# A change to a kernel

A Trainium2 kernel in raw Bass. Each change is traced through the code before it is run; then its result is given, and at the end why.

## The inputs

From the reference program:

~~~python
kernel_name = 'mk_xattn_ffn_d2_seqx_r4_82f186'
~~~

The reference program's inputs, by name, type and shape:

~~~text
x: float32 [4, 1024, 256]
ctx_1024: float32 [4, 77, 256]
mask_BxS2_ik0: int32 [4, 77]
L0_xattn_W_Q: float32 [256, 256]
L0_xattn_b_Q: float32 [256]
L0_xattn_W_K: float32 [256, 256]
L0_xattn_b_K: float32 [256]
L0_xattn_W_V: float32 [256, 256]
L0_xattn_b_V: float32 [256]
L0_xattn_W_O: float32 [256, 256]
L0_xattn_b_O: float32 [256]
L0_ffn_q_node_w: float32 [15, 256]
L0_ffn_q_node_b: float32 [15]
L0_ffn_q_w1: float32 [16, 256, 64]
L0_ffn_q_b1: float32 [16, 64]
L0_ffn_q_w2: float32 [16, 64, 256]
L0_ffn_q_b2: float32 [16, 256]
L0_ffn_k_node_w: float32 [15, 256]
L0_ffn_k_node_b: float32 [15]
L0_ffn_k_w1: float32 [16, 256, 64]
L0_ffn_k_b1: float32 [16, 64]
L0_ffn_k_w2: float32 [16, 64, 256]
L0_ffn_k_b2: float32 [16, 256]
L0_ffn_v_node_w: float32 [15, 256]
L0_ffn_v_node_b: float32 [15]
L0_ffn_v_w1: float32 [16, 256, 64]
L0_ffn_v_b1: float32 [16, 64]
L0_ffn_v_w2: float32 [16, 64, 256]
L0_ffn_v_b2: float32 [16, 256]
L1_xattn_q_w: float32 [256, 256]
L1_xattn_q_b: float32 [256]
L1_xattn_k_w: float32 [256, 256]
L1_xattn_k_b: float32 [256]
L1_xattn_v_w: float32 [256, 256]
L1_xattn_v_b: float32 [256]
L1_ffn_router_w: float32 [256, 8]
L1_ffn_router_b: float32 [8]
L1_ffn_w_c_fc: float32 [8, 256, 1024]
L1_ffn_b_c_fc: float32 [8, 1, 1024]
L1_ffn_w_gate: float32 [8, 256, 1024]
L1_ffn_b_gate: float32 [8, 1, 1024]
L1_ffn_w_c_proj: float32 [8, 1024, 256]
L1_ffn_b_c_proj: float32 [8, 1, 256]
~~~

## The kernel

This version passes the check below. Parts that the changes do not touch are left out, as marked.

~~~python
import concourse.bass as bass
from concourse import mybir
from contextlib import ExitStack
F32 = mybir.dt.float32
BF16 = mybir.dt.bfloat16
I32 = mybir.dt.int32
U32 = mybir.dt.uint32
ALU = mybir.AluOpType
ACT = mybir.ActivationFunctionType
AX = mybir.AxisListType
P = 128
B, SEQ, D = 4, 1024, 256
NT = B * SEQ // P
TPB = SEQ // P
GT = 4
DC = D // P
HEADS, DK, CTX = 16, 16, 77
HH = HEADS // 2
# ... lines 19 to 23 left out
STEPS = 2 * TPB
DRAIN = 6
LEAVES, DEPTH, LEAF_W = 16, 4, 64
NODES = LEAVES - 1
NODES3, LEAVES3 = 3 * NODES, 3 * LEAVES
# ... lines 29 to 37 left out
EXPERTS, TOPK = 8, 2
CAP = int(1.2 * TOPK * SEQ // EXPERTS)
SLOTS = B * CAP
ROW_TRASH = EXPERTS * SLOTS
# ... lines 42 to 46 left out
class Link:
    def __init__(self, eng, sem):
        self.eng, self.sem, self.base, self.n = eng, sem, 0, 0
    def restart(self, base):
        self.base, self.n = base, 0
    def count(self, ins):
        self.n += 1
        ins.then_inc(self.sem, 1)
    def wait(self):
        self.eng.wait_ge(self.sem, self.base + self.n)
    def __call__(self, ins):
        self.count(ins)
        self.wait()
def xattn_ffn_kernel(nc, x_in, ctx_in, mask_in, xa, ffn, moe, out):
    es = ExitStack()
    with es:
        def sb(name, shape, dt=F32, scope=es):
            return scope.enter_context(nc.sbuf_tensor(name, shape, dt))
        def pb(name, shape, dt=F32, scope=es):
            return scope.enter_context(nc.psum_tensor(name, shape, dt))
        def sem(name):
            return es.enter_context(nc.semaphore(name))
        x = sb("x", [P, NT, D])
        ident = sb("ident", [P, P])
# ... lines 71 to 77 stand in the diff
        kb["c"] = sb("kb_c", [P, B, DC, HH, CTX])
        vb["c"] = sb("vb_c", [CTX, B, HEADS, VW])
        neg = sb("neg", [P, B, CTX], BF16)
# ... lines 81 to 86 left out
        zq = sb("zq", [P, NT, D])
        nodew = sb("nodew", [P, DC, NODES3])
        nodeb = sb("nodeb", [P, NODES3])
        bits = sb("bits", [P, TPB * NODES3])
        path = [sb(f"path{l}", [P, TPB * 3, 2 ** (l + 1)]) for l in range(DEPTH - 1)]
        onehot = sb("onehot", [P, NT, LEAVES3], BF16)
        before = sb("before", [P, NT + 1, LEAVES3], BF16)
        tri = sb("tri", [P, P], BF16)
        ones_bf = sb("ones_bf", [P, P], BF16)
        ones_row = sb("ones_row", [P, LEAVES])
# ... lines 97 to 103 stand in the diff
        rowf = sb("rowf", [P, 3, TPB])
        row_i = sb("row_i", [P, 3, NT], U32)
        leaff = sb("leaff", [1, 3, SET_TILES])
        leaf_i = sb("leaf_i", [1, 3 * SET_TILES], I32)
        routerw = sb("routerw", [P, DC, EXPERTS])
        routerb = sb("routerb", [P, EXPERTS])
        logit = sb("logit", [P, NT, EXPERTS])
        best = sb("best", [P, NT, 8])
# ... lines 112 to 125 stand in the diff
        slots_out = nc.dram_tensor("slots_out", [EXPERTS * SLOTS, D], F32, kind="Internal").ap()
        with ExitStack() as r1:
            kb["a"] = sb("kb_a", [P, B, DC, HH, CTX], scope=r1)
# ... lines 129 to 137 left out
            sa = {
# ... lines 139 to 182 left out
        zT_of = {"b": zT, "d": dead[:, 4096:4096 + 2 * DC * P].rearrange("p (u c t) -> p u c t", u=2, c=DC)}
        yg = dead[:, YS * D:(YS + GS * TOPK) * D].rearrange("p (u k d) -> p u k d", u=GS, k=TOPK)
        st = zq[:].rearrange("p t d -> p (t d)").rearrange("p (a m w) -> p a m w", a=2, m=HID // P)
        psS = pb("psS", [P, 2, 2, 512])
        psT = pb("psT", [P, 2, 512])
        psO = pb("psO", [P, 512])
        psM = pb("psM", [P, 512])
        s_x0 = sem("x_batch0_loaded")
        s_ctx, s_x, s_w, s_mask = sem("ctx_loaded"), sem("x_loaded"), sem("weights_loaded"), sem("mask_loaded")
        s_ident, s_const, s_hs = sem("ident_ready"), sem("consts_ready"), sem("headsel_ready")
        s_poolc = sem("pool_chain")
        p_ctxT, p_ctxTc, p_k, p_kc, p_v, p_vc = (sem(n) for n in
            ("ctxT_done", "ctxT_copied", "k_done", "k_copied", "v_done", "v_copied"))
        s_kb = {L: sem(f"kb_ready_{L}") for L in "ac"}
        s_neg = sem("neg_ready")
        s_out = sem("out_stored")
        s_dve = sem("dve_chain")
        N_ = {}
        for L in "ac":
            for n in ("yT_done", "yT_copied", "q_done", "q_copied", "scores_done", "shifted", "exp_done",
                      "prT_done", "prT_copied", "pv_done", "o_ready", "oT_done", "oT_copied", "wo_done",
                      "y_ready", "x_biased", "x_updated", "chain"):
                N_[L, n] = sem(f"{L}_{n}")
        for L in "bd":
            for n in ("z_ready", "zT_done", "zT_copied", "node_done", "scores_used", "rank_done", "chain"):
                N_[L, n] = sem(f"{L}_{n}")
        for n in ("zT_done", "zT_copied", "w_copied", "h_done", "h_copied", "y_done", "y_copied"):
            N_["f", n] = sem(f"f_{n}")
        for n in ("tr_done", "tr_copied", "scores_done", "bias_ready", "exp_done", "pT_done", "pT_copied", "pv_done",
                  "x_updated", "chain"):
            N_["g", n] = sem(f"g_{n}")
# ... lines 214 to 219 stand in the diff
        s_xload = [sem(f"slots_loaded{q}") for q in range(2)]
        s_ostore = [sem(f"o_stored{u}") for u in range(YS)]
        s_yload = [sem(f"outputs_gathered{u}") for u in range(GS)]
        s_rows, s_leaf = sem("rows_ready"), sem("leaf_table_ready")
        s_scat = [sem(f"scattered{s}") for s in range(3)]
        s_qgath, s_kgath, s_vgath = sem("queries_gathered"), sem("keys_gathered"), sem("values_gathered")
        s_leafw = [sem(f"leaf_weights_loaded{s}") for s in range(3)]
        s_zload = [sem(f"tiles_loaded{g}") for g in range(FS // GB)]
        s_ystore = [sem(f"y_stored{g}") for g in range(FS // GB)]
# ... lines 229 to 235 left out
        def prep_loads_act(act):
# ... lines 237 to 243 left out
            act.dma_start(x[:, TPB:NT, :], x_v[:, TPB:NT, :]).then_inc(s_x, 16)
        N_W = 14
        def prep_pool(pool):
            ch = Link(pool, s_poolc)
            ch(nc.gpsimd.memset(ident[:], 0.0))
            nc.gpsimd.affine_select(out=ident[:], in_=ident[:], compare_op=ALU.not_equal, fill=1.0, base=0,
                                    pattern=[[-1, P]], channel_multiplier=1).then_inc(s_ident, 1)
            ch(nc.gpsimd.memset(headsel[:], 1.0 / DK ** 0.5))
            ch(nc.gpsimd.affine_select(out=headsel[:], in_=headsel[:], compare_op=ALU.is_ge, fill=0.0, base=0,
                                       pattern=[[-DK, HH]], channel_multiplier=1))
            nc.gpsimd.affine_select(out=headsel[:], in_=headsel[:], compare_op=ALU.is_ge, fill=0.0, base=DK - 1,
                                    pattern=[[DK, HH]], channel_multiplier=-1).then_inc(s_hs, 1)
# ... lines 256 to 261 left out
        def key_blocks(eng, e, L, copied):
            eng.wait_ge(p_kc, copied)
            for b in range(B):
                for j in range(DC):
                    e.tensor_tensor(
# ... lines 267 to 269 left out
                        op=ALU.mult).then_inc(s_kb[L], 1)
# ... lines 271 to 293 left out
        def prep_act(act):
            for c in range(DC):
                act.wait_ge(p_ctxT, c + 1)
                nc.scalar.copy(ctxT[:, c, :], psS[:, c, 0, 0:B * CTX]).then_inc(p_ctxTc, 1)
# ... lines 298 to 302 left out
        def prep_dve(dve):
            dve.wait_ge(s_mask, 16)
            nc.vector.tensor_scalar(neg[:].rearrange("p b s -> p (b s)"), mask_sb[:], 0, NEG,
                                    ALU.is_gt, ALU.mult).then_inc(s_neg, 1)
            dve.wait_ge(s_w, 16 * N_W)
            for n, (L, b) in enumerate((L, b) for L in "ac" for b in range(B)):
                dve.wait_ge(p_v, n + 1)
                nc.vector.tensor_tensor(
                    out=vb[L][:, b, :, 0:DK],
                    in0=psT[0:CTX, n % 2, 0:D].rearrange("p (h d) -> p h d", h=HEADS),
                    in1=bv_bc[L][:].rearrange("p (h d) -> p h d", h=HEADS), op=ALU.add).then_inc(p_vc, 1)
            dve.wait_ge(s_hs, 1)
            key_blocks(dve, nc.vector, "a", DC)
        def bodies(eng, step, chain=None, per=0):
            for k in range(STEPS):
                step(0, k, True, False)
            done = chain.base + chain.n if chain else 0
            with eng.Fori(1, B - 1) as b:
                if chain:
                    chain.restart(b * per + (done - per))
                for k in range(STEPS):
                    step(b, k, False, False)
                assert not chain or chain.n == per
            if chain:
                chain.restart(done + (B - 2) * per)
            for k in range(STEPS + DRAIN):
                step(B - 1, k, False, True)
# ... lines 330 to 336 left out
        def front_pe(pe, L, G, f, first=False):
# ... lines 338 to 353 left out
        def front_act(act, L, G, g2, f):
# ... lines 355 to 358 left out
            else:
                j, h = query_piece(f)
                act.wait_ge(N_[L, "q_done"], GT * G + (f - GT) + 1)
                nc.scalar.activation(sa["qT"][:, g2, j, h * 2 * P:(h + 1) * 2 * P], psM[:, 0:2 * P], ACT.Identity,
                                     bias=bq[L][:, j:j + 1]).then_inc(N_[L, "q_copied"], 1)
        def xattn_pe(pe, L):
            def step(b, k, first, last):
                n = STEPS * b + k
                drain = k >= STEPS
                if not drain:
                    g = k // 8
                    if k % 4 == 0:
                        pe.wait_ge(N_[L, "q_copied"], GT * (2 * b + g) + (2 if k % 8 == 0 else 4))
# ... lines 372 to 385 left out
                if out_tile:
# ... lines 387 to 389 left out
                    else:
                        pe.wait_ge(N_[L, "x_updated"], T)
# ... lines 392 to 404 left out
                if not (last and k >= 8):
                    if out_tile:
                        pe.wait_ge(N_[L, "oT_copied"], T + 1)
                    elif L == "a" and not (first and k < 7):
                        pe.wait_ge(N_[L, "x_updated"], TPB * b + (k - 7) // 2 + 1)
# ... lines 410 to 430 left out
            else:
                pe.wait_ge(N_["g", "tr_copied"], TPB + 2 * NT)
# ... lines 433 to 439 left out
        def xattn_act(act, L):
            def step(b, k, first, last):
# ... lines 442 to 459 left out
                    front_act(act, L, 2 * b + k // 8 + 1, (k // 8 + 1) % 2, k % 8)
            act.wait_ge(s_w, 16 * N_W)
# ... lines 462 to 473 stand in the diff
            ch.count(nc.vector.tensor_scalar(mean[:], mean[:], 0.5, None, ALU.mult))
            ch(nc.vector.tensor_tensor(out=t, in0=t, in1=t, op=ALU.mult))
            ch(nc.vector.scalar_tensor_tensor(v, t, D / 4.0, v, ALU.mult, ALU.add))
            ch(nc.vector.tensor_scalar(v, v, 1.0 / D, EPS, ALU.mult, ALU.add))
            ch(nc.vector.tensor_scalar(r.bitcast(I32), v.bitcast(I32), -0.5, float(0x5F3759DF), ALU.mult, ALU.add))
            for _ in range(3):
                ch(nc.vector.tensor_tensor(out=t, in0=r, in1=r, op=ALU.mult))
# ... lines 481 to 495 stand in the diff
                    par, tp, j = (k - 3) % 2, ((k - 3) // 2) % 2, (k - 3) % 2
                    dve.wait_ge(N_[L, "pv_done"], n - 2)
                    pv = psO[:, 0:HH * VW].rearrange("p (h d) -> p h d", h=HH)
                    ch(nc.vector.reciprocal(sa["rinv"][:, par, :], pv[:, :, DK]))
                    if j == 0 and not (first and k < 7):
                        dve.wait_ge(N_[L, "oT_done" if L == "a" else "x_updated"], TPB * b + (k - 3) // 2 - 1)
                    nc.vector.tensor_tensor(
                        out=sa["o"][:, tp, j * P:(j + 1) * P].rearrange("p (h d) -> p h d", h=HH),
                        in0=pv[:, :, 0:DK], in1=sa["rinv"][:, par, :].unsqueeze(2).broadcast_to([P, HH, DK]),
                        op=ALU.mult).then_inc(N_[L, "o_ready"], 1)
                if L == "a" and k % 2 == 1 and not (first and k < 7):
# ... lines 507 to 509 left out
                    nc.vector.tensor_tensor(out=x[:, T, :], in0=psM[:, 0:D], in1=x[:, T, :], op=ALU.add)\
                        .then_inc(N_[L, "x_updated"], 1)
                if k < STEPS:
# ... lines 513 to 518 left out
                    nc.vector.tensor_tensor(
                        out=sa["pr"][:, k % 2].rearrange("p (q h) s -> p q h s", q=2), in0=s,
                        in1=mx.unsqueeze(3).broadcast_to([P, 2, HQ, CTX]), op=ALU.subtract)\
                        .then_inc(N_[L, "shifted"], 1)
# ... lines 523 to 544 stand in the diff
                    pool.wait_ge(N_["a", "y_ready"], T + 1)
                    nc.gpsimd.tensor_tensor(out=x[:, T, :], in0=x[:, T, :], in1=bo_bc[:], op=ALU.add)\
                        .then_inc(N_["a", "x_biased"], 1)
            else:
                with pool.Fori(0, NT // 2) as t2:
                    for u in range(2):
                        pool.wait_ge(N_["c", "o_ready"], 4 * t2 + 2 * u + 2)
                        nc.gpsimd.tensor_tensor(out=x[:, 2 * t2 + u, :], in0=x[:, 2 * t2 + u, :],
                                                in1=sa["o"][:, u, :], op=ALU.add).then_inc(N_["c", "x_updated"], 1)
        def route_sync(sp):
            sp.dma_start(nodew[:], ffn["node_w"].rearrange("(c p) n -> p c n", p=P)).then_inc(s_node, 16)
            sp.dma_start(nodeb[:], ffn["node_b"].partition_broadcast(P)).then_inc(s_node, 16)
            sp.dma_start(routerw[:], moe["router_w"].rearrange("(c p) n -> p c n", p=P)).then_inc(s_node, 16)
            sp.dma_start(routerb[:], moe["router_b"].partition_broadcast(P)).then_inc(s_node, 16)
# ... lines 559 to 566 left out
        def consts_pool(pool, ch):
            nc.gpsimd.memset(zq[:, 0:ZR, :], 0.0).then_inc(s_zeros, 1)
            ch(nc.gpsimd.memset(tri[:], 1.0))
            ch(nc.gpsimd.affine_select(out=tri[:], in_=tri[:], compare_op=ALU.is_ge, fill=0.0, base=0,
                                       pattern=[[1, P]], channel_multiplier=-1))
            ch(nc.gpsimd.memset(ones_bf[:], 1.0))
            ch(nc.gpsimd.memset(before[:, 0, :], 0.0))
            ch(nc.gpsimd.memset(ones_row[:], 1.0))
            for s in range(3):
# ... lines 576 to 614 stand in the diff
                    T = TPB * b + k
                    act.wait_ge(N_[L, "zT_done"], T + 1)
                    if not (first and k < 2):
                        act.wait_ge(N_[L, "node_done"], T - 1)
                    nc.scalar.copy(zT_of[L][:, k % 2], psT[:, k % 2, 0:D].rearrange("p (c t) -> p c t", c=DC))\
                        .then_inc(N_[L, "zT_copied"], 1)
# ... lines 621 to 633 stand in the diff
            dve.wait_ge(s_zfill, N_ZFILL)
# ... lines 635 to 647 stand in the diff
                ch(nc.vector.tensor_scalar(p1[:, :, 1], bv[:, :, 0], 1.0, None, ALU.mult))
                for l in range(1, DEPTH):
                    w = 2 ** l
                    src = path[l - 1][:]
# ... lines 652 to 676 stand in the diff
            ch(nc.vector.tensor_copy(padded[:], cnt_i[:]))
            for s in range(3):
                r = slice(s * LEAVES, (s + 1) * LEAVES)
                ch(nc.vector.tensor_tensor_scan(incl[:, r], ones_row[:, 0:LEAVES], padded[:, r], 0.0, ALU.mult, ALU.add))
            ch(nc.vector.tensor_tensor(out=base[:], in0=incl[:], in1=padded[:], op=ALU.subtract))
            ch(nc.vector.tensor_scalar(base[:], base[:], -1.0, None, ALU.add))
            for b in range(B):
# ... lines 684 to 689 left out
                nc.vector.tensor_copy(row_i[:, :, b * TPB:(b + 1) * TPB], rowf[:]).then_inc(s_rows, 1)
            ch(nc.vector.tensor_tensor(
                out=ends[:], in0=incl[0:1].rearrange("p (s l) -> p s l", s=3).unsqueeze(2).broadcast_to([1, 3, SET_TILES, LEAVES]),
                in1=tile_row[:].unsqueeze(1).unsqueeze(3).broadcast_to([1, 3, SET_TILES, LEAVES]), op=ALU.is_le))
            ch(nc.vector.tensor_reduce(leaff[:], ends[:], AX.X, ALU.add))
            ch(nc.vector.tensor_scalar(leaff[:], leaff[:], float(LEAVES - 1), None, ALU.min))
# ... lines 696 to 702 stand in the diff
                o = psS[:, b // 2, b % 2, 0:TPB * LEAVES3]
                r = slice(b * TPB, (b + 1) * TPB)
                nc.tensor.matmul(o, tri[:], onehot[:, r, :].rearrange("p t m -> p (t m)"), start=True, stop=False)
                nc.tensor.matmul(o, ones_bf[:], before[:, r, :].rearrange("p t m -> p (t m)"), start=False, stop=True)\
                    .then_inc(N_["b", "rank_done"], 1)
# ... lines 708 to 716 stand in the diff
        def gather(pool, dst, s, T, done):
            nc.gpsimd.indirect_dma_start(
                out=dst, out_offset=None, in_=sorted_out[s][:, :],
                in_offset=bass.IndirectOffsetOnAxis(ap=row_i[:, s, T:T + 1], axis=0)).then_inc(done, 16)
        def gather_pool(pool):
            for s in range(3):
                pool.wait_ge(s_scat[s], 16 * NT)
# ... lines 724 to 761 left out
        def ffn_sync(sp):
# ... lines 763 to 769 left out
            sp.wait_ge(N_["a", "x_updated"], NT)
# ... lines 771 to 773 left out
            for s in range(3):
                sp.wait_ge(s_leafw[s], 32)
                sp.wait_ge(s_scat[s], 16 * NT)
# ... lines 777 to 800 left out
        def ffn_pe(pe):
            def step(it, u, first, last):
# ... lines 803 to 828 left out
        def ffn_act(act):
            def step(it, u, first, last):
# ... lines 831 to 847 left out
        def ffn_dve(dve):
            def step(it, u, first, last):
# ... lines 850 to 867 left out
        def sa_bodies(eng, step, chain=None, per=0):
# ... lines 869 to 881 left out
        def sa_pe(pe):
# ... lines 883 to 888 left out
            def step(b, k, first, last):
# ... lines 890 to 916 left out
                if k - 2 < TPB and not (first and k < 2):
                    pe.wait_ge(N_["g", "pT_copied"], 2 * (n - 2) + 2)
                    if not (first and k < 3):
                        pe.wait_ge(N_["g", "x_updated"], n - 2)
# ... lines 921 to 933 left out
        def sa_act(act):
            def copy_key(b, k, n):
                act.wait_ge(N_["g", "tr_done"], n)
                nc.scalar.copy(kTs[:, b % 2, :, k * P:(k + 1) * P],
                               psM[:, 0:D].rearrange("p (c t) -> p c t", c=DC)).then_inc(N_["g", "tr_copied"], 1)
# ... lines 939 to 942 left out
            def step(b, k, first, last):
# ... lines 944 to 967 left out
        def sa_dve(dve):
            ch = Link(dve, N_["g", "chain"])
            def step(b, k, first, last):
# ... lines 971 to 980 left out
                if k - 2 < TPB and not (first and k < 2):
                    T = TPB * b + k - 2
                    dve.wait_ge(N_["g", "pv_done"], n - 1)
                    ch(nc.vector.reciprocal(rsum[:, k % 2:k % 2 + 1], psum_exp[:, (k - 2) % 4:(k - 2) % 4 + 1]))
# ... lines 985 to 1066 stand in the diff
        HCH = HID // P
        def rows_of(i):
            return min(P, SLOTS - i * P)
# ... lines 1070 to 1074 left out
        def moe_sync(sp):
# ... lines 1076 to 1087 left out
            sp.wait_ge(N_["c", "x_updated"], NT)
            for q in range(2):
                load(q, q)
            sp.wait_ge(s_disp, 16 * TOPK * NT)
# ... lines 1092 to 1098 left out
        def moe_pe(pe):
# ... lines 1100 to 1125 left out
            def body(t, first, last):
                for q in range(2):
                    for blk, (c0, w) in enumerate(BLOCKS):
                        pos = q * NB + blk
                        par = pos % 2
                        if blk == 0:
                            pe.wait_ge(s_wload[q], 80 * (t + 1))
                        pe.wait_ge(N_["e", "xT_copied"], t * (2 * ROWT) + (q * ROWT + min(blk * 4 + 4, ROWT)))
                        for m_ in range(HCH):
                            n = (t * 2 * NB + pos) * HCH + m_
                            if not (first and pos == 0 and m_ < 2):
                                pe.wait_ge(N_["e", "gated"], n - 1)
                            for which, wt in enumerate((wc, wg)):
                                for c in range(DC):
                                    m = nc.tensor.matmul(psS[:, m_ % 2, which, 0:w], wt[:, q, c, m_ * P:(m_ + 1) * P],
                                                         xT[:, par, c, 0:w], start=(c == 0), stop=(c == DC - 1))
                                m.then_inc(N_["e", "hg_done"], 1)
                            if m_ == 1 and not (first and pos == 0):
                                pq, pblk = divmod(pos - 1, NB) if pos else (1, NB - 1)
                                outputs(t if pos else t - 1, pq, pblk, first)
                            if m_ == 4:
                                nq, nblk = divmod(pos + 1, NB)
                                if nq < 2:
                                    transposes(t, nq, nblk, first)
                                elif not last:
                                    transposes(t + 1, 0, 0, False)
                if last:
                    outputs(t, 1, NB - 1, False)
# ... lines 1154 to 1156 left out
        def moe_act(act):
# ... lines 1158 to 1169 left out
            def body(t, first, last):
                for q in range(2):
                    for blk, (c0, w) in enumerate(BLOCKS):
                        pos = q * NB + blk
                        for m_ in range(HCH):
                            n = (t * 2 * NB + pos) * HCH + m_
                            act.wait_ge(N_["e", "hg_done"], 2 * n + 1)
                            if not (first and pos == 0 and m_ < 2):
                                act.wait_ge(N_["e", "gated"], n - 1)
                            nc.scalar.activation(hb[:, m_ % 2, 0:w], psS[:, m_ % 2, 0, 0:w], ACT.Identity,
                                                 bias=bcg[:, q, m_:m_ + 1]).then_inc(N_["e", "h_ready"], 1)
                            if m_ == 0:
                                if pos or not first:
                                    silu(n - 1, (pos + 1) % 2, HCH - 1, BLOCKS[(pos - 1) % NB][1], first)
                            else:
                                if m_ == 1 and not (first and pos < 2):
                                    a, b_ = divmod(pos - 2, NB) if pos >= 2 else (1, pos - 2 + NB)
                                    tt = t if pos >= 2 else t - 1
                                    act.wait_ge(N_["e", "o_done"], tt * (2 * ROWT) + (a * ROWT + min(b_ * 4 + 4, ROWT)))
                                silu(n - 1, pos % 2, m_ - 1, w, first)
                            if m_ == 4:
                                nq, nblk = divmod(pos + 1, NB)
                                if nq < 2:
                                    copies(t, nq, nblk)
                                elif not last:
                                    copies(t + 1, 0, 0)
                if last:
                    silu(EP * 2 * NB * HCH - 1, 1, HCH - 1, BLOCKS[NB - 1][1], False)
            copies(0, 0, 0)
            turns(act, body)
        def moe_dve(dve):
            NB = len(BLOCKS)
            def outputs(t, q, blk, first):
                for i in range(blk * 4, min(blk * 4 + 4, ROWT)):
# ... lines 1204 to 1209 left out
                    nc.vector.tensor_tensor(out=yo[0:r, i % YS, :], in0=(psO, psM)[i % 2][0:r, 0:D], in1=bp[0:r, q, :],
                                            op=ALU.add).then_inc(N_["e", "o_copied"], 1)
            def body(t, first, last):
                for q in range(2):
                    for blk, (c0, w) in enumerate(BLOCKS):
                        pos = q * NB + blk
                        for m_ in range(HCH):
                            n = (t * 2 * NB + pos) * HCH + m_
                            dve.wait_ge(N_["e", "hg_done"], 2 * n + 2)
                            dve.wait_ge(N_["e", "h_ready"], n + 1)
                            if not (first and pos == 0 and m_ < 2):
                                dve.wait_ge(N_["e", "silu_done"], n - 1)
                            nc.vector.scalar_tensor_tensor(hg[:, m_ % 2, 0:w], psS[:, m_ % 2, 1, 0:w],
                                                           bcg[:, q, HCH + m_:HCH + m_ + 1], hb[:, m_ % 2, 0:w],
                                                           ALU.add, ALU.mult).then_inc(N_["e", "gated"], 1)
                            if m_ == 1 and not (first and pos == 0):
                                pq, pblk = divmod(pos - 1, NB) if pos else (1, NB - 1)
                                outputs(t if pos else t - 1, pq, pblk, first)
                if last:
                    outputs(t, 1, NB - 1, False)
            turns(dve, body)
            with dve.Fori(0, NT // GS) as g:
                for u in range(GS):
# ... lines 1233 to 1238 left out
                    nc.vector.scalar_tensor_tensor(x[:, T, :], yg[:, u, 1, :], prob[:, 1, bass.ds(T, 1)], x[:, T, :],
                                                   ALU.mult, ALU.add).then_inc(s_fin, 1)
        def moe_pool(pool):
# ... lines 1242 to 1247 left out
            for u in range(YS):
                pool.wait_ge(s_ostore[u], 16 * EXPERTS * ROWT // YS)
            for T in range(NT):
                if T >= GS:
                    pool.wait_ge(s_fin, T - GS + 1)
# ... lines 1253 to 1259 stand in the diff
                sp.wait_ge(s_fin, g * GS + GS)
                sp.dma_start(out_v[:, bass.ds(g * GS, GS), :], x[:, bass.ds(g * GS, GS), :]).then_inc(s_out, 16)
            sp.wait_ge(s_out, 16 * (NT // GS))
# ... lines 1263 to 1300 left out
            topk_dve(dve)
            moe_dve(dve)
        @block.tensor
# ... lines 1304 to 1316 stand in the diff
    import concourse.bacc as bacc
    from concourse.bass_utils import run_bass_kernel_spmd
    nc = bacc.Bacc("TRN2", target_bir_lowering=False, num_devices=1)
# ... lines 1320 to 1362 left out
~~~

## The check

Each version is built for the chip and then run in the instruction-level simulator with its race detector on. The run must end, and the outputs must be finite and agree with the reference within bounds. A version can fail by a data race, a semaphore race, a deadlock, NaN or inf, wrong values, a read of memory that it has not written, or a refusal by the build. The simulator fills memory that was never written with NaN and refuses most reads of bytes that still belong to an earlier tile.

## Change 1, to the kernel above

~~~diff
--- before.py
+++ after.py
@@ -71,7 +71,10 @@
         stat = sb("stat", [P, TPB, 6])
         mean = sb("mean", [P, TPB])
         rstd = sb("rstd", [P, TPB])
-        nw = sb("nw", [P, 2, TPB])
+        nw = sb("nw", [P, 2, NT])
+        stat_all = sb("stat_all", [P, NT, 6])
+        mean_all = sb("mean_all", [P, NT])
+        rstd_all = sb("rstd_all", [P, NT])
         x_v = x_in.rearrange("b (t p) d -> p (b t) d", p=P)
         out_v = out.rearrange("b (t p) d -> p (b t) d", p=P)
         kb, vb = {}, {}
@@ -97,7 +100,8 @@
         set_leaf0 = sb("set_leaf0", [1, 3, SET_TILES])
         tile_row = sb("tile_row", [1, SET_TILES])
         expert_id = sb("expert_id", [P, EXPERTS])
-        trash = sb("trash", [P, TOPK * TPB, B])
+        trash = sb("trash", [P, B, TOPK * TPB])
+        scan_on = sb("scan_on", [P, EXPERTS, TOPK * TPB])
         cnt_i = sb("cnt_i", [P, LEAVES3], I32)
         padded, incl, base = (sb(n, [P, LEAVES3]) for n in ("padded", "incl", "base"))
         rowt = sb("rowt", [P, TPB, LEAVES3])
@@ -112,14 +116,14 @@
         best_i = sb("best_i", [P, NT, 8], U32)
         choice = sb("choice", [P, NT, TOPK])
         prob = sb("prob", [P, TOPK, NT])
-        ohs = sb("ohs", [P, TOPK * TPB, B, EXPERTS], BF16)
-        ohb = sb("ohb", [P, TOPK * TPB, B, EXPERTS], BF16)
-        xrow = sb("xrow", [P, TOPK * TPB, B])
-        rankt = sb("rankt", [P, TOPK * TPB, B, EXPERTS])
-        rankf = sb("rankf", [P, TOPK * TPB, B])
-        read_i = sb("read_i", [P, TOPK * TPB, B], U32)
-        write_i = sb("write_i", [P, TOPK * TPB, B], U32)
-        batch0 = sb("batch0", [P, B])
+        ohs = sb("ohs", [P, B, EXPERTS, TOPK * TPB], BF16)
+        ohb = sb("ohb", [P, B, EXPERTS, TOPK * TPB], BF16)
+        upto = sb("upto", [P, EXPERTS, TOPK * TPB])
+        xrow = sb("xrow", [P, TOPK * TPB])
+        rankt = sb("rankt", [P, EXPERTS, TOPK * TPB])
+        rankf = sb("rankf", [P, TOPK * TPB])
+        read_i = sb("read_i", [P, B, TOPK * TPB], U32)
+        write_i = sb("write_i", [P, B, TOPK * TPB], U32)
         sorted_in, sorted_out = ([nc.dram_tensor(f"sorted_{d}{s}", [SET_ROWS, D], F32, kind="Internal").ap()
                                   for s in range(3)] for d in ("in", "out"))
         slots_in = nc.dram_tensor("slots_in", [SLOT_ROWS, D], F32, kind="Internal").ap()
@@ -214,6 +218,7 @@
         s_node, s_zeros, s_zfill, s_tables = sem("node_loaded"), sem("zeros_ready"), sem("zero_filled"), sem("tables_ready")
         for n in ("xT_done", "xT_copied", "hg_done", "h_ready", "gated", "silu_done", "o_done", "o_copied"):
             N_["e", n] = sem(f"e_{n}")
+        s_before = sem("tiles_summed")
         s_ohs, s_xrank, s_gap, s_gexp, s_disp, s_half, s_fin = (sem(n) for n in (
             "onehots_ready", "slot_ranks_done", "gap_ready", "gap_exp_done", "dispatched", "first_added", "x_final"))
         s_wload = [sem(f"expert_loaded{q}") for q in range(2)]
@@ -462,12 +467,13 @@
             for f in range(8):
                 front_act(act, L, 0, 0, f)
             bodies(act, step)
-        def tile_stats(ch, T, i):
-            ch.count(nc.vector.bn_stats(stat[:, i, :], x[:, T, :]))
-        def batch_rstd(ch):
+        def tile_stats(ch, dst, T, i):
+            ch.count(nc.vector.bn_stats(dst[:, i, :], x[:, T, :]))
+        def tiles_rstd(ch, stat, mean, rstd):
             ch.wait()
             m_even, q_even, m_odd, q_odd = (stat[:, :, i] for i in (1, 2, 4, 5))
-            v, t, r = nw[:, 0], nw[:, 1], rstd[:]
+            n = stat.shape[1]
+            v, t, r = nw[:, 0, 0:n], nw[:, 1, 0:n], rstd[:]
             ch.count(nc.vector.tensor_tensor(out=mean[:], in0=m_even, in1=m_odd, op=ALU.add))
             ch.count(nc.vector.tensor_tensor(out=t, in0=m_even, in1=m_odd, op=ALU.subtract))
             ch(nc.vector.tensor_tensor(out=v, in0=q_even, in1=q_odd, op=ALU.add))
@@ -481,15 +487,16 @@
                 ch(nc.vector.scalar_tensor_tensor(t, t, -0.5, v, ALU.mult, ALU.mult))
                 ch(nc.vector.scalar_tensor_tensor(r, t, 1.5, r, ALU.add, ALU.mult))
         LN_CHAIN = TPB + 8 + 9
-        def normalise(dst, T, i):
-            return nc.vector.tensor_scalar(dst, x[:, T, :], mean[:, i:i + 1], rstd[:, i:i + 1], ALU.subtract, ALU.mult)
+        def normalise(dst, T, m, r):
+            return nc.vector.tensor_scalar(dst, x[:, T, :], m, r, ALU.subtract, ALU.mult)
         def xattn_dve(dve, L):
             ch = Link(dve, N_[L, "chain"])
             def norm_tile(b, g, i):
                 T = GT * (2 * b + g) + i
                 if not (isinstance(b, int) and b == 0 and g == 0 and i < 2):
                     dve.wait_ge(N_[L, "yT_done"], T - 1)
-                normalise(sa["y"][:, i % 2, :], T, GT * (g % 2) + i).then_inc(N_[L, "y_ready"], 1)
+                i8 = GT * (g % 2) + i
+                normalise(sa["y"][:, i % 2, :], T, mean[:, i8:i8 + 1], rstd[:, i8:i8 + 1]).then_inc(N_[L, "y_ready"], 1)
             def step(b, k, first, last):
                 n = STEPS * b + k
                 if 3 <= k + (0 if first else 3) and k - 3 < STEPS:
@@ -523,22 +530,27 @@
                 if k < TPB and not last:
                     if L == "a" and k == 0:
                         dve.wait_ge(s_x, 16)
-                    tile_stats(ch, TPB * (b + 1) + k, k)
+                    tile_stats(ch, stat, TPB * (b + 1) + k, k)
                 if k == TPB - 1 and not last:
-                    batch_rstd(ch)
+                    tiles_rstd(ch, stat, mean, rstd)
                 if (k + 1) % 8 < GT and not (last and k + 1 >= 8):
                     norm_tile(b, (k + 1) // 8 + 1, (k + 1) % 8)
+                if k % 2 == 1 and not (first and k < 7):
+                    T = TPB * b + (k - 7) // 2
+                    dve.wait_ge(N_[L, "x_updated"], T + 1)
+                    tile_stats(ch, stat_all, T, T)
             if L == "a":
                 dve.wait_ge(s_x0, 16)
             else:
                 dve.wait_ge(N_["g", "x_updated"], NT)
             for T in range(TPB):
-                tile_stats(ch, T, T)
-            batch_rstd(ch)
+                tile_stats(ch, stat, T, T)
+            tiles_rstd(ch, stat, mean, rstd)
             for i in range(GT):
                 norm_tile(0, 0, i)
             norm_tile(0, 1, 0)
-            bodies(dve, step, ch, per=2 * STEPS + LN_CHAIN)
+            bodies(dve, step, ch, per=2 * STEPS + TPB + LN_CHAIN)
+            ch.wait()
         def xattn_pool(pool, L):
             if L == "a":
                 with pool.Fori(0, NT) as T:
@@ -576,39 +588,42 @@
                 ch(nc.gpsimd.memset(set_leaf0[:, s, :], float(s % 2 * LEAVES)))
             ch(nc.gpsimd.iota(tile_row[:], pattern=[[P, SET_TILES]], base=0, channel_multiplier=0,
                               allow_small_or_imprecise_dtypes=True))
-            ch(nc.gpsimd.iota(batch0[:], pattern=[[CAP, B]], base=0, channel_multiplier=0,
-                              allow_small_or_imprecise_dtypes=True))
+            ch(nc.gpsimd.memset(scan_on[:], 1.0))
+            ch(nc.gpsimd.memset(scan_on[:, :, 0:1], 0.0))
             ch(nc.gpsimd.iota(expert_id[:], pattern=[[1, EXPERTS]], base=0, channel_multiplier=0,
                               allow_small_or_imprecise_dtypes=True))
-            nc.gpsimd.iota(trash[:], pattern=[[P * B, TOPK * TPB], [P, B]], base=ROW_TRASH, channel_multiplier=1,
+            nc.gpsimd.iota(trash[:], pattern=[[P * TOPK * TPB, B], [P, TOPK * TPB]], base=ROW_TRASH, channel_multiplier=1,
                            allow_small_or_imprecise_dtypes=True).then_inc(s_tables, 1)
         def transposed_z(pe, L, T, k):
             for c in range(DC):
                 m = nc.tensor.transpose(psT[:, k % 2, c * P:(c + 1) * P], zq[:, T, c * P:(c + 1) * P], ident[:])
             m.then_inc(N_[L, "zT_done"], 1)
-        def route_pe(pe, L, w, width, wait_w):
-            wait_w(pe)
-            def scores(b, k, first):
+        def score_bank(b):
+            return (psO, psM)[b % 2]
+        def route_pe(pe, L, w, width, after):
+            def scores(b, k):
                 T = TPB * b + k
                 pe.wait_ge(N_[L, "zT_copied"], T + 1)
-                if k == 0 and not first:
-                    pe.wait_ge(N_[L, "scores_used"], b)
+                if k == 0 and b >= 2:
+                    pe.wait_ge(N_[L, "scores_used"], b - 1)
                 for c in range(DC):
-                    m = nc.tensor.matmul(psO[:, k * width:(k + 1) * width], zT_of[L][:, k % 2, c, :], w[:, c, :],
+                    m = nc.tensor.matmul(score_bank(b)[:, k * width:(k + 1) * width], zT_of[L][:, k % 2, c, :], w[:, c, :],
                                          start=(c == 0), stop=(c == DC - 1))
                 m.then_inc(N_[L, "node_done"], 1)
-            def body(b, first):
+            pe.wait_ge(s_node, 64)
+            for b in range(B):
                 for k in range(TPB):
                     T = TPB * b + k
                     pe.wait_ge(N_[L, "z_ready"], T + 1)
-                    if not (first and k < 2):
+                    if T >= 2:
                         pe.wait_ge(N_[L, "zT_copied"], T - 1)
                     transposed_z(pe, L, T, k)
                     if k:
-                        scores(b, k - 1, first)
-                scores(b, TPB - 1, first)
-            for b in range(B):
-                body(b, b == 0)
+                        scores(b, k - 1)
+                scores(b, TPB - 1)
+                if b:
+                    after(b - 1)
+            after(B - 1)
         def route_act(act, L):
             def body(b, first):
                 for k in range(TPB):
@@ -621,13 +636,16 @@
             body(0, True)
             with act.Fori(1, B) as b:
                 body(b, False)
-        def route_norm(dve, ch, L, b):
-            for k in range(TPB):
-                tile_stats(ch, TPB * b + k, k)
-            batch_rstd(ch)
-            for k in range(TPB):
-                normalise(zq[:, TPB * b + k, :], TPB * b + k, k).then_inc(N_[L, "z_ready"], 1)
-        TREE_CHAIN = LN_CHAIN + 1 + 2 + 2 * (DEPTH - 1) + TPB - 1
+        def route_norm(L, b):
+            for T in range(TPB * b, TPB * (b + 1)):
+                normalise(zq[:, T, :], T, mean_all[:, T:T + 1], rstd_all[:, T:T + 1]).then_inc(N_[L, "z_ready"], 1)
+        def route_dve(ch, L, batch):
+            tiles_rstd(ch, stat_all, mean_all, rstd_all)
+            route_norm(L, 0)
+            for b in range(B):
+                if b + 1 < B:
+                    route_norm(L, b + 1)
+                batch(b)
         def tree_dve(dve):
             ch = Link(dve, N_["b", "chain"])
             dve.wait_ge(s_node, 64)
@@ -635,13 +653,14 @@
             dve.wait_ge(N_["a", "x_updated"], NT)
             dve.wait_ge(s_tables, 1)
             ch(nc.vector.tensor_scalar(nodeb[:], nodeb[:], -1.0, None, ALU.mult))
-            def body(b, first):
-                route_norm(dve, ch, "b", b)
+            def batch(b):
                 dve.wait_ge(N_["b", "node_done"], TPB * (b + 1))
-                ch(nc.vector.tensor_tensor(
+                i = nc.vector.tensor_tensor(
                     out=bits[:].rearrange("p (t n) -> p t n", t=TPB),
-                    in0=psO[:, 0:TPB * NODES3].rearrange("p (t n) -> p t n", t=TPB),
-                    in1=nodeb[:].unsqueeze(1).broadcast_to([P, TPB, NODES3]), op=ALU.is_ge))
+                    in0=score_bank(b)[:, 0:TPB * NODES3].rearrange("p (t n) -> p t n", t=TPB),
+                    in1=nodeb[:].unsqueeze(1).broadcast_to([P, TPB, NODES3]), op=ALU.is_ge)
+                i.then_inc(N_["b", "scores_used"], 1)
+                dve.wait_ge(N_["b", "scores_used"], b + 1)
                 bv = bits[:].rearrange("p (m n) -> p m n", n=NODES)
                 p1 = path[0][:]
                 ch.count(nc.vector.tensor_scalar(p1[:, :, 0], bv[:, :, 0], -1.0, 1.0, ALU.mult, ALU.add))
@@ -652,25 +671,14 @@
                     if l < DEPTH - 1:
                         dst = path[l][:].rearrange("p m (w two) -> p m w two", two=2)
                     else:
-                        dst = onehot[:, bass.ds(b * TPB, TPB), :].rearrange("p t (m w two) -> p (t m) w two", m=3, two=2)
+                        dst = onehot[:, b * TPB:(b + 1) * TPB, :].rearrange("p t (m w two) -> p (t m) w two", m=3, two=2)
                     ch(nc.vector.tensor_tensor(out=dst[:, :, :, 1], in0=src, in1=bv[:, :, w - 1:2 * w - 1], op=ALU.mult))
                     ch(nc.vector.tensor_tensor(out=dst[:, :, :, 0], in0=src, in1=dst[:, :, :, 1], op=ALU.subtract))
-                if not first:
-                    dve.wait_ge(N_["b", "scores_used"], b)
-                for k in range(TPB):
-                    T = TPB * b + k
+                for T in range(TPB * b, TPB * (b + 1)):
                     i = nc.vector.tensor_tensor(out=before[:, T + 1, :], in0=before[:, T, :], in1=onehot[:, T, :], op=ALU.add)
-                    if k < TPB - 1:
-                        ch(i)
-                    else:
-                        i.then_inc(N_["b", "scores_used"], 1)
-            ch.restart(1)
-            body(0, True)
-            with dve.Fori(1, B) as b:
-                ch.restart(b * TREE_CHAIN + 1)
-                body(b, False)
-                assert ch.n == TREE_CHAIN, ch.n
-            ch.restart(B * TREE_CHAIN + 1)
+                    i.then_inc(s_before, 1)
+                    dve.wait_ge(s_before, T + 1)
+            route_dve(ch, "b", batch)
             dve.wait_ge(N_["b", "rank_done"], 1)
             ch(nc.vector.tensor_scalar(cnt_i[:], psO[:, 0:LEAVES3], float(P - 1), None, ALU.add))
             ch(nc.vector.tensor_scalar(cnt_i[:], cnt_i[:], 7, 7, ALU.arith_shift_right, ALU.logical_shift_left))
@@ -696,7 +704,7 @@
             nc.vector.tensor_tensor(out=leaf_i[:].rearrange("p (s t) -> p s t", s=3), in0=leaff[:],
                                     in1=set_leaf0[:], op=ALU.add).then_inc(s_leaf, 1)
         def rank_pe(pe):
-            pe.wait_ge(N_["b", "scores_used"], B)
+            pe.wait_ge(s_before, NT)
             nc.tensor.matmul(psO[:, 0:LEAVES3], ones_bf[:], before[:, NT, :], start=True, stop=True)\
                 .then_inc(N_["b", "rank_done"], 1)
             for b in range(B):
@@ -708,9 +716,10 @@
         def scatter_pool(pool):
             pool.wait_ge(s_zfill, N_ZFILL)
             pool.wait_ge(N_["b", "z_ready"], NT)
-            pool.wait_ge(s_rows, B)
             for s in range(3):
                 for T in range(NT):
+                    if s == 0 and T % TPB == 0:
+                        pool.wait_ge(s_rows, T // TPB + 1)
                     nc.gpsimd.indirect_dma_start(
                         out=sorted_in[s][:, :], out_offset=bass.IndirectOffsetOnAxis(ap=row_i[:, s, T:T + 1], axis=0),
                         in_=zq[:, T, :], in_offset=None).then_inc(s_scat[s], 16)
@@ -985,82 +994,74 @@
                     nc.vector.scalar_tensor_tensor(x[:, T, :], psO[:, 0:D], rsum[:, k % 2:k % 2 + 1], x[:, T, :],
                                                    ALU.mult, ALU.add).then_inc(N_["g", "x_updated"], 1)
             sa_bodies(dve, step, ch, per=2 * TPB)
-        def topk_pe(pe):
-            pe.wait_ge(s_ohs, 1)
-            nc.tensor.matmul(psS[:, 0, 0, :], tri[:], ohs[:].rearrange("p q b e -> p (q b e)"), start=True, stop=False)
-            nc.tensor.matmul(psS[:, 0, 0, :], ones_bf[:], ohb[:].rearrange("p q b e -> p (q b e)"), start=False, stop=True)\
+        def topk_pe(pe, b):
+            pe.wait_ge(s_ohs, b + 1)
+            o = psS[:, b // 2, b % 2, 0:EXPERTS * TOPK * TPB]
+            nc.tensor.matmul(o, tri[:], ohs[:, b].rearrange("p e q -> p (e q)"), start=True, stop=False)
+            nc.tensor.matmul(o, ones_bf[:], ohb[:, b].rearrange("p e q -> p (e q)"), start=False, stop=True)\
                 .then_inc(s_xrank, 1)
         def topk_act(act):
-            act.wait_ge(s_gap, 1)
+            act.wait_ge(s_gap, B)
             nc.scalar.activation(prob[:, 1, :], prob[:, 1, :], ACT.Exp).then_inc(s_gexp, 1)
         def topk_dve(dve):
             ch = Link(dve, N_["d", "chain"])
             dve.wait_ge(N_["c", "x_updated"], NT)
             dve.wait_ge(s_node, 16 * 4)
-            def body(b):
-                route_norm(dve, ch, "d", b)
+            def batch(b):
+                tiles = slice(TPB * b, TPB * (b + 1))
                 dve.wait_ge(N_["d", "node_done"], TPB * (b + 1))
                 nc.vector.tensor_tensor(
-                    out=logit[:, bass.ds(b * TPB, TPB), :],
-                    in0=psO[:, 0:TPB * EXPERTS].rearrange("p (t e) -> p t e", t=TPB),
+                    out=logit[:, tiles, :],
+                    in0=score_bank(b)[:, 0:TPB * EXPERTS].rearrange("p (t e) -> p t e", t=TPB),
                     in1=routerb[:].unsqueeze(1).broadcast_to([P, TPB, EXPERTS]), op=ALU.add)\
                     .then_inc(N_["d", "scores_used"], 1)
-            with dve.Fori(0, B) as b:
-                ch.restart(b * LN_CHAIN)
-                body(b)
-                assert ch.n == LN_CHAIN
-            ch.restart(B * LN_CHAIN)
-            dve.wait_ge(N_["d", "scores_used"], B)
-            for T in range(NT):
-                ch.count(nc.vector.max(best[:, T, :], logit[:, T, :]))
-            ch.wait()
-            for T in range(NT):
-                ch.count(nc.vector.max_index(best_i[:, T, :], best[:, T, :], logit[:, T, :]))
-            nc.vector.tensor_tensor(out=prob[:, 1, :], in0=best[:, :, 1], in1=best[:, :, 0], op=ALU.subtract)\
-                .then_inc(s_gap, 1)
-            ch.wait()
-            ch(nc.vector.tensor_copy(choice[:], best_i[:, :, 0:TOPK]))
-            for k in range(TOPK):
-                ch.count(nc.vector.tensor_tensor(
-                    out=ohs[:, k * TPB:(k + 1) * TPB],
-                    in0=choice[:, :, k].rearrange("p (b t) -> p t b", b=B).unsqueeze(3).broadcast_to([P, TPB, B, EXPERTS]),
-                    in1=expert_id[:].unsqueeze(1).unsqueeze(1).broadcast_to([P, TPB, B, EXPERTS]), op=ALU.is_equal))
-            ch(nc.vector.memset(ohb[:, 0], 0.0))
-            for q in range(TOPK * TPB - 1):
-                i = nc.vector.tensor_tensor(out=ohb[:, q + 1], in0=ohb[:, q], in1=ohs[:, q], op=ALU.add)
-                if q < TOPK * TPB - 2:
-                    ch(i)
-                else:
-                    i.then_inc(s_ohs, 1)
+                dve.wait_ge(N_["d", "scores_used"], b + 1)
+                for T in range(TPB * b, TPB * (b + 1)):
+                    ch.count(nc.vector.max(best[:, T, :], logit[:, T, :]))
+                ch.wait()
+                for T in range(TPB * b, TPB * (b + 1)):
+                    ch.count(nc.vector.max_index(best_i[:, T, :], best[:, T, :], logit[:, T, :]))
+                nc.vector.tensor_tensor(out=prob[:, 1, tiles], in0=best[:, tiles, 1], in1=best[:, tiles, 0], op=ALU.subtract)\
+                    .then_inc(s_gap, 1)
+                ch.wait()
+                ch(nc.vector.tensor_copy(choice[:, tiles, :], best_i[:, tiles, 0:TOPK]))
+                for k in range(TOPK):
+                    ch.count(nc.vector.tensor_tensor(
+                        out=ohs[:, b, :, k * TPB:(k + 1) * TPB],
+                        in0=choice[:, tiles, k].unsqueeze(1).broadcast_to([P, EXPERTS, TPB]),
+                        in1=expert_id[:].unsqueeze(2).broadcast_to([P, EXPERTS, TPB]), op=ALU.is_equal))
+                ch.wait()
+                ch(nc.vector.tensor_tensor_scan(upto[:].rearrange("p e q -> p (e q)"), scan_on[:].rearrange("p e q -> p (e q)"),
+                                                ohs[:, b].rearrange("p e q -> p (e q)"), 0.0, ALU.mult, ALU.add))
+                nc.vector.tensor_tensor(out=ohb[:, b], in0=upto[:], in1=ohs[:, b], op=ALU.subtract).then_inc(s_ohs, 1)
+                for k in range(TOPK):
+                    ch.count(nc.vector.tensor_scalar(xrow[:, k * TPB:(k + 1) * TPB], choice[:, tiles, k],
+                                                     float(SLOTS), float(b * CAP - 1), ALU.mult, ALU.add))
+                dve.wait_ge(s_xrank, b + 1)
+                ch(nc.vector.tensor_tensor(
+                    out=rankt[:], in0=psS[:, b // 2, b % 2, 0:EXPERTS * TOPK * TPB].rearrange("p (e q) -> p e q", e=EXPERTS),
+                    in1=ohs[:, b], op=ALU.mult))
+                ch(nc.vector.tensor_reduce(rankf[:], rankt[:].rearrange("p e q -> p q e"), AX.X, ALU.add))
+                ch(nc.vector.scalar_tensor_tensor(xrow[:], rankf[:], float(CAP), xrow[:], ALU.min, ALU.add))
+                nc.vector.tensor_copy(read_i[:, b, :], xrow[:]).then_inc(s_rows, 1)
+                ch(nc.vector.tensor_scalar(rankf[:], rankf[:], float(CAP), None, ALU.is_le))
+                ch(nc.vector.tensor_tensor(out=xrow[:], in0=xrow[:], in1=trash[:, b, :], op=ALU.subtract))
+                ch(nc.vector.tensor_tensor(out=xrow[:], in0=xrow[:], in1=rankf[:], op=ALU.mult))
+                nc.vector.tensor_tensor(out=write_i[:, b, :], in0=xrow[:], in1=trash[:, b, :], op=ALU.add).then_inc(s_rows, 1)
+            route_dve(ch, "d", batch)
             dve.wait_ge(s_gexp, 1)
             ch(nc.vector.tensor_scalar(prob[:, 0, :], prob[:, 1, :], 1.0, None, ALU.add))
             ch(nc.vector.reciprocal(prob[:, 0, :], prob[:, 0, :]))
             ch(nc.vector.tensor_tensor(out=prob[:, 1, :], in0=prob[:, 1, :], in1=prob[:, 0, :], op=ALU.mult))
-            for k in range(TOPK):
-                ch.count(nc.vector.tensor_scalar(xrow[:, k * TPB:(k + 1) * TPB],
-                                                 choice[:, :, k].rearrange("p (b t) -> p t b", b=B),
-                                                 float(SLOTS), -1.0, ALU.mult, ALU.add))
-            ch.wait()
-            ch(nc.vector.tensor_tensor(out=xrow[:], in0=xrow[:], in1=batch0[:].unsqueeze(1).broadcast_to([P, TOPK * TPB, B]),
-                                       op=ALU.add))
-            dve.wait_ge(s_xrank, 1)
-            ch(nc.vector.tensor_tensor(out=rankt[:].rearrange("p q b e -> p (q b e)"), in0=psS[:, 0, 0, :],
-                                       in1=ohs[:].rearrange("p q b e -> p (q b e)"), op=ALU.mult))
-            ch(nc.vector.tensor_reduce(rankf[:], rankt[:], AX.X, ALU.add))
-            ch(nc.vector.scalar_tensor_tensor(xrow[:], rankf[:], float(CAP), xrow[:], ALU.min, ALU.add))
-            nc.vector.tensor_copy(read_i[:], xrow[:]).then_inc(s_rows, 1)
-            ch(nc.vector.tensor_scalar(rankf[:], rankf[:], float(CAP), None, ALU.is_le))
-            ch(nc.vector.tensor_tensor(out=xrow[:], in0=xrow[:], in1=trash[:], op=ALU.subtract))
-            ch(nc.vector.tensor_tensor(out=xrow[:], in0=xrow[:], in1=rankf[:], op=ALU.mult))
-            nc.vector.tensor_tensor(out=write_i[:], in0=xrow[:], in1=trash[:], op=ALU.add).then_inc(s_rows, 1)
         def dispatch_pool(pool):
-            pool.wait_ge(s_rows, B + 2)
-            for k in range(TOPK):
-                for T in range(NT):
-                    nc.gpsimd.indirect_dma_start(
-                        out=slots_in[:, :],
-                        out_offset=bass.IndirectOffsetOnAxis(ap=write_i[:, k * TPB + T % TPB, T // TPB:T // TPB + 1], axis=0),
-                        in_=zq[:, T, :], in_offset=None).then_inc(s_disp, 16)
+            for b in range(B):
+                pool.wait_ge(s_rows, B + 2 * (b + 1))
+                for k in range(TOPK):
+                    for t in range(TPB):
+                        nc.gpsimd.indirect_dma_start(
+                            out=slots_in[:, :],
+                            out_offset=bass.IndirectOffsetOnAxis(ap=write_i[:, b, k * TPB + t:k * TPB + t + 1], axis=0),
+                            in_=zq[:, b * TPB + t, :], in_offset=None).then_inc(s_disp, 16)
         EP = EXPERTS // 2
         ROWT = -(-SLOTS // P)
         BLOCKS = [(c, min(512, SLOTS - c)) for c in range(0, SLOTS, 512)]
@@ -1253,7 +1254,7 @@
                 for k in range(TOPK):
                     nc.gpsimd.indirect_dma_start(
                         out=yg[:, T % GS, k, :], out_offset=None, in_=slots_out[:, :],
-                        in_offset=bass.IndirectOffsetOnAxis(ap=read_i[:, k * TPB + T % TPB, T // TPB:T // TPB + 1], axis=0))\
+                        in_offset=bass.IndirectOffsetOnAxis(ap=read_i[:, T // TPB, k * TPB + T % TPB:k * TPB + T % TPB + 1], axis=0))\
                         .then_inc(s_yload[T % GS], 16)
         def final_sync(sp):
             with sp.Fori(0, NT // GS) as g:
@@ -1304,13 +1305,12 @@
         def _(pe):
             prep_pe(pe)
             xattn_pe(pe, "a")
-            route_pe(pe, "b", nodew, NODES3, lambda pe: pe.wait_ge(s_node, 64))
+            route_pe(pe, "b", nodew, NODES3, lambda b: None)
             rank_pe(pe)
             ffn_pe(pe)
             sa_pe(pe)
             xattn_pe(pe, "c")
-            route_pe(pe, "d", routerw, EXPERTS, lambda pe: None)
-            topk_pe(pe)
+            route_pe(pe, "d", routerw, EXPERTS, lambda b: topk_pe(pe, b))
             moe_pe(pe)
 def kernel(**inputs):
     import numpy as np
~~~

### Trace

Step 1, the hunks in order.
- `nw` widens to NT; `stat_all`, `mean_all`, `rstd_all` are new.
- `trash` becomes `[P, B, 16]`; `scan_on` is new.
- `ohs`, `ohb`, `read_i`, `write_i` put batch first; `xrow`, `rankt`, `rankf` become per batch; `upto` is new; `batch0` goes.
- `s_before` is new.
- `tile_stats`, `tiles_rstd`, `normalise` take their buffers as arguments.
- The attention step also takes statistics of finished tiles; `per` grows by TPB, and a closing `ch.wait()` is added.
- Pool constants: two `scan_on` memsets and a new `trash` pattern.
- `route_pe` alternates psO and psM, and calls `after`.
- `route_dve` normalises one batch ahead; the tree becomes `batch(b)`.
- `rank_pe` waits on `s_before`; the scatter waits on `s_rows` per batch.
- Top-k, its ranks in psS, and the dispatch become per batch; the gather index follows.

Step 2, space. Added: nw 192 B, stat_all 768, mean_all and rstd_all 256, scan_on 512, upto 512. Removed: xrow 192, rankt 1536, rankf 192, batch0 16. Net growth is 304 B per partition; the total cannot be formed from the printed lines.

Step 3, chain count in `xattn_dve`. Does `assert not chain or chain.n == per` still hold? A middle trip has k=0..15, and the odd k give 8 new `ch.count`, which is TPB. The rstd part is still 8 + 9 counts, so `per` grows by exactly TPB. Batch 0 adds only k=7,9,...,15, five counts, but `done` is read from the chain, so that is absorbed. The last batch has k up to 21. Agreement holds.

Step 4, which tiles get statistics? T = 8b + (k-7)//2. Batch 0 gives T=0..4. Batch 1, k=1 gives 8-3=5, and k=15 gives 12. Batch 3 runs from 21 (k=1) to 31 (k=21). All 32 slots of `stat_all` are written once per pass, and the closing `ch.wait()` covers the last of them before another chain's `tiles_rstd` reads.

Step 5, can `dve.wait_ge(N_[L, "x_updated"], T + 1)` block? In "a" the DVE issues the increment itself, earlier in the same step under the same odd-k condition; its T is left out, but PE's visible wait `TPB * b + (k - 7) // 2 + 1` names the same tile. In "c" Pool increments after `o_ready` 4*t2+2*u+2 = 2T+2. For T=0 those two come at k=3 and k=4, while the wait is at k=7. For T=31 they come at k=17 and 18, and the wait is at k=21. Pool needs nothing later from DVE, so no cycle. The wait also orders Pool's write of `x[:, T, :]` before `bn_stats`.

Step 6, `tiles_rstd` with two widths. `nw[:, 0, 0:n]` has n=8 or 32 and fits; `bitcast` keeps 4-byte elements. The closing `ch(...)` waits for every earlier count, `mean` included, so `normalise` reads finished values. Later use of `stat` and `nw` is on DVE behind those waits.

Step 7, PSUM in `route_pe`. b=0 fills psO, b=1 psM, b=2 psO after `scores_used` ≥ 1, b=3 psM after ≥ 2. DVE increments on the instruction that reads the bank, so each reuse follows the read. Is the first psM write safe against attention? In "a" psM is last read by the `x_updated` adds, and `tree_dve` waits NT of those before any `z_ready` that PE needs. The ACT reads of psM for the queries precede `q_copied`, which PE waited on. The Trainium skill's PSUM page says to guard by bank and quadrant; these waits do that. Transposes use psT, two banks, guarded by `zT_copied` T-1 for T≥2; T and k have the same parity.

Step 8, is there a cycle in "d"? DVE: norm 0, norm 1, batch 0. Batch 0 needs `node_done` 8, raises `s_ohs` to 1, then waits `s_xrank` 1. PE runs block 1, whose 16 `z_ready` are already issued and whose scores need no `scores_used`, then `after(0)` waits `s_ohs` 1. It proceeds. DVE does norm 2 and batch 1; PE's block 2 needs `z_ready` 24 and `scores_used` 1, both given, then `after(1)`. Batch 3 meets `after(B - 1)` at the end. In ACT, `topk_act` waits `s_gap` 4, raised in batch 3 before any wait on `s_gexp`. No cycle.

Step 9, tree batch. `bits` is waited through `scores_used` b+1, still by DVE alone. The sum `before[:, T + 1, :]` waits `s_before` T+1, counting 1..32 across batches. `rank_pe` waits for 32, which also follows every `onehot` write and the DVE reads of psO and psM. `before[:, 0, :]` is written by Pool ahead of `s_tables`. The chain no longer restarts, and its one Link counts on continuously. Fine.

Step 10, scatter. `s_rows` reaches b+1 after batch b's `row_i` copy; s=0 waits 1, 2, 3, 4 at T=0, 8, 16, 24, so s=1 and 2 have all four. DVE meanwhile writes other columns of `row_i`.

Step 11, the rank arithmetic. `scan_on` is 0 at q=0 of each expert and 1 elsewhere, so state*scan_on + ohs restarts per expert; the second memset is ordered by `ch`, and `s_tables` comes later. `ohb = upto - ohs` is the exclusive count, as the removed loop gave, at most 16 and exact in bf16. `tri` plus ones gives the inclusive rank. The matmul width is 128, and `psS[:, b // 2, b % 2]` is a separate bank per batch. The reduce over `"p e q -> p q e"` sums over experts. The row is e*SLOTS + b*CAP - 1 + min(rank, CAP), equal to the old sum with `batch0`. `trash` reaches ROW_TRASH + 2048*3 + 128*15 + 127, the same 8192 rows as before.

Step 12, DVE dependencies in the batch. `max` to `max_index` is waited; `choice` follows `ch.wait()`; `ohs` is waited before the scan; the scan before `ohb`; `xrow` counts are covered by the `ch` at `rankt`. The `read_i` copy reads `xrow`, whose next write comes after the waited `rankf` compare. The next batch rewrites `xrow`, `upto` and `rankf` after many waited instructions. Every read after a write has its semaphore.

Step 13, dispatch. Waits are 6, 8, 10, 12, and after batch b `s_rows` is 4 + 2(b+1). Both indices are `[P, 1]` slices in the new layout. Their zq tiles were finished, since DVE waited on `node_done` behind PE's `z_ready`. The total of `s_disp` stays 64 DMAs. Could `moe_pe` overwrite psS bank 3 while DVE reads it? Its matmuls need `xT_copied`, hence slot loads that follow `s_disp` in full, hence the last `s_rows`, after that read. `prob` is finished by DVE before its own final use.

Step 14, weighing. No fault was found. The riskiest new access is PE's reuse of psO at b=2, closed by `pe.wait_ge(N_[L, "scores_used"], b - 1)`; next is the scan with a bf16 second input, about which the Trainium skill says nothing. Hidden callers of the renamed helpers cannot be seen. The forecast is a pass.

Verdict before the run: it passes the check (chance of passing: 83 in 100).

### Result

The version passed the check.

## Why change 1 passed

A near version failed with a data race:

~~~text
RaceCondition: Single-core race (core 0)
READ(stat_all) without proper synchronization with prior op WRITE(stat_all) which is DVE instruction #1451, but this READ is only synchronized with DVE instructions through #1450.
Prior Instruction I-9046 : DVE BNStats wait:S[c_x_updated]>=31 out=[dt.float32@stat_all_set+180:[[192, 128], [1, 6]]] in=[dt.float32@x_set+7680:[[8192, 128], [1, 256]]]  update:S[c_chain]++1
Current Instruction I-9052 : DVE TensorTensor wait:S[d_chain]>=0 out=[dt.float32@mean_all_set:[[32, 128], [1, 32]]] in=[dt.float32@stat_all_set+1:[[192, 128], [6, 32]], dt.float32@stat_all_set+4:[[192, 128], [6, 32]]] op=AluOpType.add  update:S[d_chain]++1
~~~

From that version to this one:

~~~diff
--- before.py
+++ after.py
@@ -551,4 +551,5 @@
             norm_tile(0, 1, 0)
             bodies(dve, step, ch, per=2 * STEPS + TPB + LN_CHAIN)
+            ch.wait()
         def xattn_pool(pool, L):
             if L == "a":
~~~

The easiest place to break was the handover of `stat_all` between two chains. The attention step now writes it with `tile_stats(ch, stat_all, T, T)`, which only counts on the attention chain (`c_chain` or `a_chain`). The readers run later in `route_dve`, whose `tiles_rstd` begins with `ch.wait()`, but on the new chain (`d_chain` or `b_chain`). On `d_chain`, which has counted nothing yet, that wait says nothing about the attention chain's increments. The added `ch.wait()` after `bodies(...)` in `xattn_dve` makes DVE wait for all of them.

The near version lacks only that line. Its message names the pair: a `BNStats` writing `stat_all_set+180`, updating `c_chain`, and a `TensorTensor` add reading `stat_all` after `wait:S[d_chain]>=0`. Offset 180 is 30 × 6, so the write is tile 30. In the "c" pass, tile 30's `bn_stats` comes at k=19 of the last batch and tile 31's at k=21, with no chain wait after them in the printed lines.

The rule, matched by the message: a DVE read after a DVE write needs a wait or an explicit drain between them; program order is not enough, and the skill's Vector page says that the per-op DRAIN does not make such a read safe. For "a" the message says nothing: `tree_dve` waits for its own later DVE instruction, `ch(nc.vector.tensor_scalar(nodeb[:], nodeb[:], -1.0, None, ALU.mult))`, before `route_dve` reads `stat_all`.

On a chip. No chip run of this version is shown, and a pass in the simulator leaves that open.

The trace in hindsight. The forecast was right. Step 4 decided it: "the closing `ch.wait()` covers the last of them before another chain's `tiles_rstd` reads" is the very line the near version lacks. Recounted: tile 5 at batch 1, k=1; tile 12 at k=15; tile 21 at batch 3, k=1; tile 31 at k=21; psO reuse at b=2 waits for 1. Step 14 ranked psO reuse as the riskiest access, although step 4's handover was where the near version broke. Step 5 rested on a left-out T for "a" and took it from PE's printed wait. The pass settles for the checker the doubt about the scan with a bf16 input and the left-out callers.

To carry over. When a buffer written under one semaphore chain becomes read under another on the same DVE queue, check that the writing chain is waited out before the read; a wait on a new chain that has counted nothing yet, here `wait:S[d_chain]>=0`, does not cover it.
